# A change to a kernel

A Trainium2 kernel in raw Bass. Each change is traced through the code before it is run; then its result is given, and at the end why.

## The inputs

The reference program's inputs, by name, type and shape:

~~~text
x: float32 [32, 128, 512]
cond_1024: float32 [32, 512]
L0_cond_Wx: float32 [512, 2048]
L0_cond_Wh: float32 [512, 2048]
L0_cond_b: float32 [2048]
L1_cond_W_z: float32 [512, 512]
L1_cond_U_z: float32 [512, 512]
L1_cond_C_z: float32 [512, 512]
L1_cond_b_z: float32 [512]
L1_cond_W_r: float32 [512, 512]
L1_cond_U_r: float32 [512, 512]
L1_cond_C_r: float32 [512, 512]
L1_cond_b_r: float32 [512]
L1_cond_W: float32 [512, 512]
L1_cond_U: float32 [512, 512]
L1_cond_C: float32 [512, 512]
L1_cond_b: float32 [512]
~~~

## The kernel

This version passes the check below. Parts that the changes do not touch are left out, as marked.

~~~python
import concourse.bass as bass
from concourse import mybir
from contextlib import ExitStack
def lstm_then_gru(nc, x, cond, wx, wh, b0, w_z, u_z, c_z, b_z, w_r, u_r, c_r, b_r, w_h, u_h, c_h, b_h, out):
    f32 = mybir.dt.float32
    f16 = mybir.dt.float16
    bf16 = mybir.dt.bfloat16
    i32 = mybir.dt.int32
    ALU = mybir.AluOpType
    ACT = mybir.ActivationFunctionType
    AX = mybir.AxisListType
    B, T, D = x.shape
    P = 128
    K = D // P
    J = P // B
    GL, GG = 4, 3
    U = 8
    LAG = 1
    FL, F = 4, 8
    Q = 4
    NG = T // Q
    HI, LO = 0, 1
    PASSES = [(HI, HI), (HI, LO), (LO, HI)]
    FW = 28
    NL = 4
    SLAB = 2048
    assert T % U == 0 and J == K == 4 and U == 2 * Q and F == 2 * Q and FL == Q == NL and FW % Q == 0
    EXPONENT = 0x7F800000
    TOP = 14
    DOWN = 32
    LEAST = 2.0 ** (-2 * (16 + DOWN))
    HALF_BITS = float((129 + 2 * DOWN) << 22)
    def inverse_bits(n):
        return float((2 * 127 + n) << 23)
    def natural(a, t, count=Q):
        return a[:, t:t + count, :].rearrange("b t (k j p) -> j b (t k) p", k=K, j=J)
    with ExitStack() as ctx:
        def sbuf(name, shape, dt=f32):
            return ctx.enter_context(nc.sbuf_tensor(name, shape, dt))
        def psum(name, shape, dt=f32):
            return ctx.enter_context(nc.psum_tensor(name, shape, dt))
        def sem(name):
            return ctx.enter_context(nc.semaphore(name))
# ... lines 44 to 60 left out
        def a_x(r): return sc[:, r, 0:1]
        def a_h(r): return sc[:, r, 1:2]
        def r_l(r): return sc[:, r, 2:3]
        def a_y(r): return sc[:, r, 3:4]
        def a_g(r): return sc[:, r, 4:5]
        def r_g(r): return sc[:, r, 5:6]
        term0 = sbuf("term0", [P, GL, P])
        term1 = sbuf("term1", [P, GG * P])
        x_nat = sbuf("x_nat", [P, 2, Q * P])
        xT = sbuf("xT", [P, 2, Q * P])
        x2T = sbuf("x2T", [P, 2, 2, Q * P], f16)
# ... lines 72 to 103 left out
        h0_in = sem("h0_in")
        x_in = [sem(f"x_in{n}") for n in range(2)]
        wx_in = [sem(f"wx_in{k}") for k in range(K)]
        wh_in = [sem(f"wh_in{k}") for k in range(K)]
        w1_in = [sem(f"w1_in{g}") for g in range(GG)]
        u1_in = [sem(f"u1_in{g}") for g in range(GG)]
# ... lines 110 to 132 left out
        raw_x = sem("raw_x")
# ... lines 134 to 137 left out
        xT_done = sem("xT_done")
# ... lines 139 to 170 left out
        g_lo = sem("g_lo")
        oT_done = sem("oT_done")
        o_done = sem("o_done")
        y_nat_done = sem("y_nat_done")
        block = ctx.enter_context(nc.Block())
        T_WH, T_W_SQUARES, T_U_SQUARES, T_WU_SCALE = 1, 2, 3, 4
        HALVES = 2
        assert LAG == 1 and T_WU_SCALE + 5 == F + LAG
        def ticks(tick):
            for t in range(T + LAG):
                tick(t, t % U, t // U)
        def runs_lstm(t):
            return t < T
        def runs_gru(t):
            return t >= LAG
        def rows(j):
            return slice(B * j, B * j + B)
        def place(area, n):
            flat = area[:].rearrange("p a k n -> p (a k n)") if area is wh2 else area[:].rearrange("p a k g n -> p (a k g n)")
            return flat[:, 2 * SLAB * n:2 * SLAB * (n + 1)].bitcast(f32)
        def by_gate(value):
            return value.rearrange("p (k n) -> p k n", k=K)
        wx_raw = [place(wh2, k) for k in range(K)]
        wh_raw = [place(w12, 0), place(w12, 1), place(w12, 2), place(u12, 0)]
        w_raw = [stage[:, g, :] for g in range(GG)]
        u_raw = [stage[:, GG + g, :] for g in range(GG)]
        c_raw = [place(u12, 1), place(u12, 2), o_area[:].rearrange("p a r n -> p (a r n)")]
        l_squared = x2T[:].rearrange("p r a n -> p (r a n)")
        g_squared = o_nat.rearrange("p r n -> p (r n)").bitcast(f16)
        N2 = SLAB // 2
        wx_again = [stage[:, k, :] for k in range(K)]
        b11, b12 = stage[:, 0:2, 0:N2], stage[:, 0:2, N2:]
        b21, b22 = stage[:, 2:4, 0:N2], stage[:, 2:4, N2:]
        t1, t3, t4, t2 = b11, b12, b21, b22
        N_T1, N_T3, N_T2, N_T4 = range(4)
        def parts(slab):
            return stage[:, slab, :].bitcast(f16).rearrange("p (a k n) -> p a k n", a=2, k=2)
        t_parts = [parts(4), parts(5), parts(0), parts(1)]
        t_whole = [t1, t3, t2, t4]
        pre = stage[:, 2, :].rearrange("p (t n) -> p t n", t=NL)
        xs = stage[:, 3, 0:Q * P]
        xs2 = stage[:, 3, Q * P:3 * Q * P].bitcast(f16).rearrange("p (r a n) -> p r a n", r=2, a=2)
        def blocks(x_group):
            v = x_group.rearrange("p (m s h c) -> p m s h c", m=2, s=2, h=2)
            return [v[:, :, a, b, :] for a in range(2) for b in range(2)]
        def in_pairs(n):
            return xs[:, P * n:P * n + P].rearrange("p (m c) -> p m c", m=2)
        T_AGAIN, T_MADE = 9, 12
        QUARTERS = 4
        T_HIGH = {12: (0,), 13: (1,), 14: (2, 3), 15: (4, 5), 16: (6, 7), 18: (8, 9), 19: (10, 11), 20: (12, 13), 21: (14,), 22: (15,)}
        T_LOW = {13: (0,), 14: (1,), 15: (2,), 16: (3, 4), 17: (5, 6), 18: (7,), 19: (8,), 20: (9, 10), 21: (11, 12), 22: (13, 14), 23: (15,)}
        NG_W = FW // Q
        assert max(T_LOW) <= FW - 5
        def quarter(area, p):
            return area[:, p % QUARTERS // 2, N2 // 2 * (p % 2):N2 // 2 * (p % 2 + 1)]
        @block.sync
        def _(sp):
            def load(t, r):
                for j in range(J):
                    sp.dma_start(x_nat[rows(j), r, :].rearrange("b (n p) -> b n p", p=B), natural(x, t)[j]
                                 ).then_inc(x_in[r], 16)
            def load_gate(to, w, done):
                sp.dma_start(by_gate(to), w.rearrange("(k p) n -> p k n", p=P)).then_inc(done, 16)
            for j in range(J // 2):
                sp.dma_start(x_nat[rows(j), 0, :].rearrange("b (n p) -> b n p", p=B), natural(x, 0)[j]).then_inc(x_in[0], 16)
            for k in range(K):
                sp.dma_start(wx_raw[k], wx[P * k:P * k + P, :]).then_inc(wx_in[k], 16)
            for k in range(K):
                sp.dma_start(wh_raw[k], wh[P * k:P * k + P, :]).then_inc(wh_in[k], 16)
            load(Q, 1)
            for g, w in enumerate((w_z, w_r, w_h)):
                load_gate(w_raw[g], w, w1_in[g])
            for g, w in enumerate((c_z, c_r, c_h)):
                load_gate(c_raw[g], w, c1_in[g])
            for g, w in enumerate((u_z, u_r, u_h)):
                load_gate(u_raw[g], w, u1_in[g])
            def store(t, r, group):
                sp.wait_ge(o_done, group + 1)
                for j in range(J):
                    sp.dma_start(natural(out, t)[j], o_nat[rows(j), r, :].rearrange("b (n p) -> b n p", p=B)
                                 ).then_inc(out_done[r], 16)
            def tick(t, n, i):
                q, r = n % Q, n // Q
                group = 2 * i + r
                if q == 0 and (group + 2 < NG):
                    sp.wait_ge(xT_done, group + 1)
                    load(t + 2 * Q, r)
                if t == T_AGAIN:
                    sp.wait_ge(cand_ps, F - 1)
                    sp.wait_ge(w1_split, HALVES * GG)
                    sp.wait_ge(u1_split, HALVES * GG)
                    for k in range(K):
                        sp.dma_start(wx_again[k], wx[P * k:P * k + P, :]).then_inc(again_in, 16)
                if q == Q - 1 and group >= 1:
                    store(Q * (group - 1), 1 - r, group - 1)
            ticks(tick)
            r = (NG - 1) % 2
            for t, count, done in ((T - Q, Q - 1, NG), (T - 1, 1, NG + 1)):
                sp.wait_ge(o_done, done)
                c = P * (t % Q)
                for j in range(J):
                    sp.dma_start(natural(out, t, count)[j], o_nat[rows(j), r, c:c + P * count].rearrange("b (n p) -> b n p", p=B)
                                 ).then_inc(out_done[r], 16)
            for r in range(2):
                sp.wait_ge(out_done[r], 16 * J * (NG // 2 + 1 + r))
        @block.gpsimd
        def _(pool):
            for j in range(J):
                pool.dma_start(h_nat[rows(j), :].rearrange("b (k p) -> b k p", k=K), cond.rearrange("b (k j p) -> j b k p", k=K, j=J)[j]
                               ).then_inc(h0_in, 16)
            for j in range(J):
                pool.dma_start(term0[rows(j), :, :].rearrange("b g (k p) -> b (g k) p", k=K),
                               b0.rearrange("(o n j p) -> j o n p", o=1, n=GL * K, j=J)[j].to_broadcast([B, GL * K, B])
                               ).then_inc(bias0_in, 16)
            for g, b in enumerate((b_z, b_r, b_h)):
                for j in range(J):
                    pool.dma_start(term1[rows(j), P * g:P * g + P].rearrange("b (k p) -> b k p", k=K),
                                   b.rearrange("(o k j p) -> j o k p", o=1, k=K, j=J)[j].to_broadcast([B, K, B])
                                   ).then_inc(bias1_in, 16)
            for r in range(2):
                pool.sem_inc(out_done[r], 16 * J)
            def add_out(s, m, group):
                pool.wait_ge(gT_done, s + 1)
                r, q = m // Q, m % Q
                if q == 0 and (s >= 2 * Q):
                    pool.wait_ge(o_done, group - 1)
                nc.gpsimd.tensor_tensor(oT[:, r, q, :], yT[:, q, :], gT[:, m % 2, :], ALU.add).then_inc(oT_done, 1)
            def make_t(n, k):
                to, of, less = ((t1, b12, b11), (t3, b22, b12), (t2, b22, t1), (t4, b21, t2))[n]
                if 2 * n + k >= 2:
                    pool.wait_ge(t_made, 2 * n + k - 1)
                nc.gpsimd.tensor_tensor(to[:, k, :], of[:, k, :], less[:, k, :], ALU.subtract).then_inc(t_made, 1)
            def make_s(r, group):
                a11, a12, a21, a22 = blocks(xT[:, r, :])
                s1, s2, s3, s4 = (in_pairs(m) for m in range(4))
                before = 4 * (group - NG_W)
                pool.wait_ge(xT_done, group + 1)
                if group > NG_W:
                    pool.wait_ge(xs_lo, group - NG_W)
                else:
                    pool.wait_ge(t_split, 4 * QUARTERS)
                nc.gpsimd.tensor_tensor(s1, a21, a22, ALU.add).then_inc(xs_done, 1)
                nc.gpsimd.tensor_tensor(s3, a11, a21, ALU.subtract).then_inc(xs_done, 1)
                pool.wait_ge(xs_done, before + 1)
                nc.gpsimd.tensor_tensor(s2, s1, a11, ALU.subtract).then_inc(xs_done, 1)
                pool.wait_ge(xs_done, before + 3)
                nc.gpsimd.tensor_tensor(s4, a12, s2, ALU.subtract).then_inc(xs_done, 1)
            def tick(t, n, i):
                q, r = n % Q, n // Q
                group = 2 * i + r
                if T_MADE <= t < T_MADE + 8:
                    if t == T_MADE:
                        pool.wait_ge(again_in, 16 * K)
                    pool.wait_ge(g_done, t - LAG + 1)
                    make_t((t - T_MADE) // 2, t % 2)
                if t > LAG:
                    m = (n - LAG - 1) % U
                    add_out(t - LAG - 1, m, (t - LAG - 1) // Q)
                if runs_lstm(t):
                    pool.wait_ge(hT_done, t + 1)
                    if q == 0:
                        pool.wait_ge(xT_done, group + 1)
                    if Q <= t < F + Q:
                        pool.wait_ge(zr_ps, t - Q + 1)
                        pool.wait_ge(oT_done, t - Q + 1)
                    nc.gpsimd.tensor_tensor(yT[:, q, :], xT[:, r, P * q:P * q + P], hT[:, n % 2, :], ALU.add
                                            ).then_inc(yT_done, 1)
                if F <= t < T:
                    pool.wait_ge(yT_done, t + 1)
                    pool.wait_ge(scg_done, group + 1)
                    nc.gpsimd.tensor_scalar(y_scaled[:, n % 2, :], yT[:, q, :], a_y(r), None, ALU.mult
                                            ).then_inc(y_scaled_done, 1)
                    pool.wait_ge(y_hi, t + 1 - F)
                    nc.gpsimd.tensor_tensor(y2T[:, q, LO, :], y_scaled[:, n % 2, :], y2T[:, q, HI, :], ALU.subtract
                                            ).then_inc(y_lo, 1)
                if q == Q - 1 and NG_W <= group + 2 < NG:
                    make_s(r, group + 2)
                if t == T - 1:
                    pool.wait_ge(h_done, T)
                    nc.gpsimd.tensor_tensor(y_nat[:], x_nat[:, r, P * q:P * q + P], h_nat[:], ALU.add).then_inc(y_nat_done, 1)
            ticks(tick)
        @block.scalar
        def _(act):
            for j in range(J // 2, J):
                act.dma_start(x_nat[rows(j), 0, :].rearrange("b (n p) -> b n p", p=B), natural(x, 0)[j]).then_inc(x_in[0], 16)
            act.wait_ge(zeroed, 1)
            nc.scalar.activation(col["dummy"], col["dummy"], ACT.Sigmoid).then_inc(table_up, 1)
            def total(squared, value, n, done):
                nc.scalar.activation(squared, value, ACT.Square, scale=2.0 ** -DOWN, accum_out=sums[:, n:n + 1]).then_inc(done, 1)
            def hi_part(w2, value, scale, done):
                nc.scalar.mul(w2, value, scale).then_inc(done, 1)
            def wx_squared(k):
                act.wait_ge(wx_in[k], 16)
                if k > 0:
                    act.wait_ge(wx_squares, k)
                total(l_squared, wx_raw[k], k, wx_squares)
            def wh_squared(k):
                act.wait_ge(wh_in[k], 16)
                if k == 0:
                    act.wait_ge(wx_squares, K)
                else:
                    act.wait_ge(wh_squares, k)
                total(l_squared, wh_raw[k], K + k, wh_squares)
            def wx_high(k):
                hi_part(wx2[:, HI, k, :], wx_raw[k], col["a_wx"], wx_hi)
            def wh_high(k):
                hi_part(wh2[:, HI, k, :], wh_raw[k], col["a_wh"], wh_hi)
            def w_squared(g):
                act.wait_ge(w1_in[g], 16)
                if g == 0:
                    act.wait_ge(cond_ps, 1)
                else:
                    act.wait_ge(w1_squares, g)
                total(g_squared, w_raw[g], 2 * K + g, w1_squares)
            def u_squared(g):
                act.wait_ge(u1_in[g], 16)
                if g == 0:
                    act.wait_ge(w1_squares, GG)
                else:
                    act.wait_ge(u1_squares, g)
                total(g_squared, u_raw[g], 2 * K + GG + g, u1_squares)
            def w_high(g):
                hi_part(w12[:, HI, :, g, :], by_gate(w_raw[g]), col["a_w"], w1_hi)
            def u_high(g):
                hi_part(u12[:, HI, :, g, :], by_gate(u_raw[g]), col["a_u"], u1_hi)
            def t_high(p):
                n = p // QUARTERS
                act.wait_ge(t_made, 2 * n + 1 + p % QUARTERS // 2)
                if n == N_T2:
                    act.wait_ge(t_split, QUARTERS + QUARTERS // 2)
                if n == N_T4:
                    act.wait_ge(t_split, 2 * QUARTERS)
                hi_part(quarter(t_parts[n][:, HI], p), quarter(t_whole[n], p), col["a_wx"], t_hi)
            for k in range(K):
                wx_squared(k)
            wh_squared(0)
            act.wait_ge(wx_scale, 1)
            wx_high(1)
            wx_high(2)
            wh_squared(1)
            def after_state(t):
                if t == 0:
                    wh_squared(2)
                    wh_squared(3)
                if t == T_WH:
                    wx_high(3)
                    act.wait_ge(wh_scale, 1)
                    act.wait_ge(gates_ps, 2)
                    act.wait_ge(wx_split, 2)
                    wh_high(0)
                    wh_high(1)
                    wh_high(2)
                if t == T_W_SQUARES:
                    w_squared(0)
                if t == T_U_SQUARES:
                    u_squared(0)
                if t == T_WU_SCALE + 1:
                    w_high(2)
                if t == T_WU_SCALE + 2:
                    u_high(2)
            def after_cand(t):
                if t == T_WH:
                    wh_high(3)
                if t == T_W_SQUARES:
                    w_squared(1)
                    w_squared(2)
                if t == T_U_SQUARES:
                    u_squared(1)
                    u_squared(2)
                if t == T_WU_SCALE:
                    act.wait_ge(w1_scale, 1)
                    act.wait_ge(gates_ps, FL)
                    act.wait_ge(wh_split, HALVES * K)
                    w_high(0)
                    w_high(1)
                if t == T_WU_SCALE + 1:
                    act.wait_ge(u1_scale, 1)
                    u_high(0)
                    u_high(1)
            def tick(t, n, i):
                s, q, r = t - LAG, n % Q, n // Q
                group = 2 * i + r
                if runs_lstm(t):
                    act.wait_ge(tg_sum, t + 1)
                    nc.scalar.activation(tg_cell[:, 0:P], gates[:, 3 * P:4 * P], ACT.Tanh)
                    act.wait_ge(ifo_sum, t + 1)
                    nc.scalar.activation(ifo, ifo, ACT.Sigmoid).then_inc(ifo_done, 1)
                    act.wait_ge(cell_done, t + 2)
                    nc.scalar.activation(tanh_c[:], cell, ACT.Tanh).then_inc(tanh_c_done, 1)
                if t > T_MADE and t in T_HIGH:
                    t_high(T_HIGH[t][0])
                if t == T_WH:
                    after_state(t)
                if runs_gru(t):
                    act.wait_ge(zr_sum, s + 1)
                    nc.scalar.activation(zr[:], zr[:], ACT.Sigmoid).then_inc(zr_done, 1)
                if FL - 1 <= t < T - 1:
                    act.wait_ge(hT_done, t + 1)
                    if (n + 1) % Q == 0:
                        act.wait_ge(scl_done, group + 2)
                    nc.scalar.mul(h2T[:, HI, :], hT[:, n % 2, :], a_h((n + 1) % U // Q)).then_inc(h_hi, 1)
                if F <= t < T:
                    act.wait_ge(y_scaled_done, t + 1 - F)
                    if t >= F + Q:
                        act.wait_ge(zr_ps, t - Q + 1)
                    nc.scalar.copy(y2T[:, q, HI, :], y_scaled[:, n % 2, :]).then_inc(y_hi, 1)
                if (q == 1 and 0 < group < NG_W - 1) or t == 2:
                    act.wait_ge(xT_done, group + 2)
                    act.wait_ge(scl_done, group + 2)
                    if t >= 2 * Q:
                        act.wait_ge(gates_ps, t - 1)
                    nc.scalar.mul(x2T[:, 1 - r, HI, :], xT[:, 1 - r, :], a_x(1 - r)).then_inc(x_hi, 1)
                if t == T_MADE:
                    t_high(T_HIGH[t][0])
                elif len(T_HIGH.get(t, ())) > 1:
                    t_high(T_HIGH[t][1])
                if t != T_WH:
                    after_state(t)
                if runs_gru(t):
# ... lines 490 to 506 left out
        def _(dve):
# ... lines 508 to 515 left out
            def link(instruction):
                links[0] += 1
                instruction.then_inc(link_done, 1)
                dve.wait_ge(link_done, links[0])
            def inverse(to, of, n):
                return nc.vector.tensor_scalar(to.bitcast(i32), of.bitcast(i32), -1.0, inverse_bits(n), ALU.mult, ALU.add)
            def power(to, of):
                return nc.vector.tensor_scalar(to.bitcast(i32), of.bitcast(i32), EXPONENT, None, ALU.bitwise_and)
            def weight_scale(n, first, count, name, done):
                dve.wait_ge(squares_ps, min(n + 1, 3))
                to = powers[:, n:n + 1]
                link(nc.vector.tensor_reduce(to, ps_squares[:, first:first + count], AX.X, ALU.add))
                link(nc.vector.tensor_scalar(to, to, LEAST, None, ALU.max))
                link(power(to, to))
                link(nc.vector.tensor_scalar(to.bitcast(i32), to.bitcast(i32), 0.5, HALF_BITS, ALU.mult, ALU.add))
                link(power(to, to))
                inverse(col[name], to, TOP).then_inc(done, 1)
                dve.wait_ge(done, 1)
            def common(n, w):
                link(nc.vector.tensor_tensor(col["larger"], powers[:, n:n + 1], powers[:, n + 1:n + 2], ALU.max))
                link(inverse(col["inv_larger"], col["larger"], 0))
                nc.vector.tensor_scalar(undo[:, w:w + 1], col["larger"], 2.0 ** (-2 * TOP), None, ALU.mult)
                link(nc.vector.tensor_scalar(factors[:, n:n + 2], powers[:, n:n + 2], col["inv_larger"], None, ALU.mult))
            def hi_part(hi, value, scale):
                return nc.vector.tensor_scalar(hi, value, scale, None, ALU.mult)
            def lo_part(lo, value, scale, hi):
                return nc.vector.scalar_tensor_tensor(lo, value, scale, hi, ALU.mult, ALU.subtract)
            def undone(to, ps, scale, term):
                return nc.vector.scalar_tensor_tensor(to, ps, scale, term, ALU.mult, ALU.add)
            def lstm_scales(r, group):
                dve.wait_ge(bound_ps, group)
                t0, t1, a = (base[:, r, c:c + 1] for c in range(3))
                if group < NG_W:
                    nc.vector.tensor_scalar(t0, ps_bound[:, r:r + 1], 1.0, None, ALU.add).then_inc(base_done, 1)
                else:
                    nc.vector.tensor_scalar(t0, ps_bound[:, r:r + 1], 1.0, 4.0, ALU.add, ALU.mult).then_inc(base_done, 1)
                dve.wait_ge(base_done, 3 * group - 2)
                power(t1, t0).then_inc(base_done, 1)
                dve.wait_ge(base_done, 3 * group - 1)
                inverse(a, t1, TOP).then_inc(base_done, 1)
                dve.wait_ge(base_done, 3 * group)
                nc.vector.tensor_scalar(sc[:, r, 0:2], factors[:, 0:2], a, None, ALU.mult)
                nc.vector.tensor_scalar(sc[:, r, 2:3], undo[:, 0:1], t1, None, ALU.mult).then_inc(scl_done, 1)
            def gru_scales(r, group):
                nc.vector.tensor_scalar(sc[:, r, 3:5], factors[:, 2:4], base[:, r, 2:3], None, ALU.mult)
                nc.vector.tensor_scalar(r_g(r), undo[:, 1:2], base[:, r, 1:2], None, ALU.mult).then_inc(scg_done, 1)
            def largest(r):
                nc.vector.tensor_reduce(raw[:, r:r + 1], x_nat[:, r, :], AX.X, ALU.max, apply_absolute_value=True
                                        ).then_inc(raw_x, 1)
            def turn(r):
                nc.vector.transpose(xT[:, r, :], x_nat[:, r, :]).then_inc(xT_done, 1)
            dve.wait_ge(x_in[0], 16 * J)
            turn(0)
            dve.wait_ge(h0_in, 16 * J)
            nc.vector.transpose(h0T[:], h_nat[:]).then_inc(h0T_done, 1)
            def wx_low(k):
                lo_part(wx2[:, LO, k, :], wx_raw[k], col["a_wx"], wx2[:, HI, k, :]).then_inc(wx_split, 1)
            def wh_low(k, half):
                dve.wait_ge(wh_hi, k + 1)
                c = slice(SLAB // HALVES * half, SLAB // HALVES * (half + 1))
                lo_part(wh2[:, LO, k, c], wh_raw[k][:, c], col["a_wh"], wh2[:, HI, k, c]).then_inc(wh_split, 1)
            def w_low(g, half):
                dve.wait_ge(w1_hi, g + 1)
                k = slice(K // HALVES * half, K // HALVES * (half + 1))
                lo_part(w12[:, LO, k, g, :], by_gate(w_raw[g])[:, k], col["a_w"], w12[:, HI, k, g, :]).then_inc(w1_split, 1)
            def u_low(g, half):
                dve.wait_ge(u1_hi, g + 1)
                k = slice(K // HALVES * half, K // HALVES * (half + 1))
                lo_part(u12[:, LO, k, g, :], by_gate(u_raw[g])[:, k], col["a_u"], u12[:, HI, k, g, :]).then_inc(u1_split, 1)
            def t_low(p):
                n = p // QUARTERS
                dve.wait_ge(t_hi, p + 1)
                lo_part(quarter(t_parts[n][:, LO], p), quarter(t_whole[n], p), col["a_wx"], quarter(t_parts[n][:, HI], p)
                        ).then_inc(t_split, 1)
            weight_scale(0, 0, K, "a_wx", wx_scale)
            link(hi_part(wx2[:, HI, 0, :], wx_raw[0], col["a_wx"]))
            wx_low(0)
            dve.wait_ge(wx_hi, 1)
            wx_low(1)
            dve.wait_ge(bias0_in, 16 * J)
            def after_sums(t):
                if t == T_WH:
                    weight_scale(1, K, K, "a_wh", wh_scale)
            def after_state(t):
                if t == 0:
                    dve.wait_ge(wx_hi, 2)
                    wx_low(2)
                    dve.wait_ge(x_in[1], 16 * J)
                    largest(1)
                if t == T_WH:
                    common(0, 0)
                    turn(1)
                    lstm_scales(1, 1)
                    dve.wait_ge(wx_hi, 3)
                    wx_low(3)
                    wh_low(0, 0)
                    wh_low(0, 1)
                    wh_low(1, 0)
                    dve.wait_ge(bias1_in, 16 * GG * J)
                    dve.wait_ge(cond_ps, 1)
                    link(nc.vector.tensor_tensor(term1[:], ps_c[:, 0:GG * P], term1[:], ALU.add))
            def after_cell(t):
                if t == T_WU_SCALE + 2:
                    w_low(1, 1)
                if t == T_WU_SCALE + 3:
                    u_low(0, 0)
                if t == T_WU_SCALE + 4:
                    u_low(1, 1)
                    u_low(2, 0)
                if t in T_LOW:
                    t_low(T_LOW[t][-1])
            def after_keep(t):
                if t == T_WH + 1:
                    wh_low(2, 1)
                if t == T_WU_SCALE:
                    weight_scale(2, 2 * K, GG, "a_w", w1_scale)
                if t == T_WU_SCALE + 1:
                    w_low(0, 0)
                if t == T_WU_SCALE + 2:
                    w_low(2, 0)
                if t == T_WU_SCALE + 3:
                    u_low(0, 1)
                if t == T_WU_SCALE + 4:
                    u_low(2, 1)
            def after_cand(t):
                if t == T_WH:
                    wh_low(1, 1)
                    wh_low(2, 0)
                if t == T_WH + 1:
                    wh_low(3, 0)
                    wh_low(3, 1)
                if t == T_WU_SCALE:
                    weight_scale(3, 2 * K + GG, GG, "a_u", u1_scale)
                    common(2, 1)
                if t == T_WU_SCALE + 1:
                    w_low(0, 1)
                    w_low(1, 0)
                if t == T_WU_SCALE + 2:
                    w_low(2, 1)
                if t == T_WU_SCALE + 3:
                    u_low(1, 0)
            H1, H2 = slice(0, 2 * P), slice(2 * P, 4 * P)
            def bias0(half):
                return term0[:].rearrange("p g c -> p (g c)")[:, half]
            def evict(n, u, to, ps, term):
                dve.wait_ge(seven_ps, 2 * (u - FW) + n)
                undone(to, ps, r_l(u // Q % 2), term).then_inc(evicted, 1)
            def first_out(u):
                evict(1, u, pre[:, u % NL, H1], ps_l[(u + 1) % NL][:, H2], bias0(H1))
            def fifth_out(u):
                evict(2, u, pre[:, (u + 1) % NL, H2], ps_fifth[:, H1], bias0(H2))
            def sixth_out(u):
                dve.wait_ge(evicted, 2 * (u - FW) + 2)
                evict(3, u, pre[:, u % NL, H2], ps_l[(u + 1) % NL][:, H2], pre[:, (u + 1) % NL, H2])
            def seventh_out(u):
                evict(4, u, pre[:, (u + 1) % NL, H1], ps_l[(u + 1) % NL][:, H2], bias0(H1))
            def new_state(t, n):
                dve.wait_ge(tanh_c_done, t + 1)
                nc.vector.tensor_tensor(h_nat[:], gates[:, 2 * P:3 * P], tanh_c[:], ALU.mult).then_inc(h_done, 1)
                dve.wait_ge(h_done, t + 1)
                if t >= 2:
                    dve.wait_ge(yT_done, t - 1)
                nc.vector.transpose(hT[:, n % 2, :], h_nat[:]).then_inc(hT_done, 1)
            def turn_out(r, group, count=Q):
                dve.wait_ge(oT_done, Q * group + count)
                nc.vector.transpose(o_nat[:, r, 0:P * count], oT[:, r, 0:count].rearrange("p t c -> p (t c)")).then_inc(o_done, 1)
            def tick(t, n, i):
                s, q, r = t - LAG, n % Q, n // Q
                group = 2 * i + r
                m = (n - LAG) % U
                r_s = m // Q
# ... lines 687 to 700 left out
                if q == 0 and NG_W <= group + 1 < NG:
                    lstm_scales(1 - r, group + 1)
                if q == 1 and NG_W <= group + 1 < NG:
                    dve.wait_ge(x_hi, group + 1)
                    lo_part(x2T[:, 1 - r, LO, :], xT[:, 1 - r, :], a_x(1 - r), x2T[:, 1 - r, HI, :]).then_inc(x_lo, 1)
                if q == 2 and NG_W <= group + 2 < NG:
                    dve.wait_ge(x_in[r], 16 * J * (i + 2))
                    largest(r)
                if q == 3 and group >= 1 and t < T:
                    dve.wait_ge(out_done[1 - r], 16 * J * ((group - 1) // 2 + 1))
# ... lines 711 to 718 left out
                after_cell(t)
                if t == T_WH:
                    new_state(t, n)
                    after_state(t)
# ... lines 723 to 725 left out
                if gru:
# ... lines 727 to 729 left out
                    undone(zr[:], ps_g[s % 2][:, 0:2 * P], r_g(r_s), term1[:, 0:2 * P]).then_inc(zr_sum, 1)
                if lstm and t != T_WH:
                    new_state(t, n)
                if gru:
# ... lines 734 to 746 left out
                if FL - 1 <= t < T - 1:
# ... lines 748 to 750 left out
                    lo_part(h2T[:, LO, :], hT[:, n % 2, :], a_h(r_h), h2T[:, HI, :]).then_inc(h_lo, 1)
                if t != T_WH:
                    after_state(t)
                if gru:
# ... lines 755 to 757 left out
                if q == 0 and 0 < group < NG_W - 1:
                    if t >= Q:
                        dve.wait_ge(yT_done, t)
                    turn(1 - r)
                    lstm_scales(1 - r, group + 1)
                if q == 3 and NG_W <= group + 2 < NG:
                    dve.wait_ge(yT_done, t + 1)
# ... lines 765 to 775 left out
                if q == 3 and group + 2 < NG_W:
                    dve.wait_ge(x_in[r], 16 * J * (i + 2))
                    largest(r)
                if gru:
                    if s > 0:
# ... lines 781 to 808 left out
        def _(pe):
            by_pass = [(a, b, k) for a, b in PASSES for k in range(K)]
            def product(bank, c0, c1, moving, still, first, last, opens, closes, steps=by_pass):
                for a, b, k in steps[first:last]:
                    for j in range(J):
                        mm = nc.tensor.matmul(bank[B * j:B * j + B, c0:c1].rearrange("p (n c) -> p n c", c=B),
                                              still(a, k), moving(b, k, j),
                                              start=opens and (a, b, k) == steps[0],
                                              stop=closes and (a, b, k) == steps[-1], skip_group_check=True)
                return mm
            def as_given(bank, c0, still, weights, chunk, opens, closes):
                for j in range(J):
                    mm = nc.tensor.matmul(bank[rows(j), c0:c0 + weights.shape[1] // J].rearrange("p (n c) -> p n c", c=B),
                                          still[:, B * chunk:B * chunk + B],
                                          weights.rearrange("p (n j c) -> p j n c", j=J, c=B)[:, j],
                                          start=opens, stop=closes, skip_group_check=True)
                return mm
            def wx_of(b, k, j):
                return wx2[:, b, k, :].rearrange("p (n j c) -> p j n c", j=J, c=B)[:, j]
            def wh_of(b, k, j):
                return wh2[:, b, k, :].rearrange("p (n j c) -> p j n c", j=J, c=B)[:, j]
            def w_of(b, k, j):
                return w12[:, b, k, :, :].rearrange("p g (n j c) -> p j (g n) c", j=J, c=B)[:, j]
            def u_of(g0, g1):
                return lambda b, k, j: u12[:, b, k, g0:g1, :].rearrange("p g (n j c) -> p j (g n) c", j=J, c=B)[:, j]
            def x_of(r, q):
                return lambda a, k: x2T[:, r, a, P * q + B * k:P * q + B * k + B]
            def y_of(q):
                return lambda a, k: y2T[:, q, a, B * k:B * k + B]
            def state_of(s2T):
                return lambda a, k: s2T[:, a, B * k:B * k + B]
            HALF, WAIT = 6, 8
            END = len(by_pass)
            def bound(r, group):
                pe.wait_ge(raw_x, group)
                for j in range(J):
                    mm = nc.tensor.matmul(ps_bound[rows(j), r:r + 1], ones16[:], raw[:, r:r + 1], start=True, stop=True)
                mm.then_inc(bound_ps, 1)
            def squares(first, count):
                nc.tensor.matmul(ps_squares[:, first:first + count], ones[:], sums[:, first:first + count],
                                 start=True, stop=True).then_inc(squares_ps, 1)
            def gate_as_given(bank, g, still, raw_weights, chunks, opens, closes):
                for k in chunks:
                    mm = as_given(bank, P * g, still, by_gate(raw_weights)[:, k, :], k, opens and (g, k) == (0, 0), closes and k == K - 1)
                return mm
            FOURTH = 3
            halves = [(a, b, k) for a, b in PASSES for k in range(K // 2)]
            def seventh(bank, half, operand, weights, opens, first=0, last=len(halves)):
                for a, b, k in halves[first:last]:
                    for j in range(J):
                        mm = nc.tensor.matmul(bank[rows(j), 2 * P * half:2 * P * half + 2 * P].rearrange("p (n c) -> p n c", c=B),
                                              operand(a, k),
                                              weights(b, k).rearrange("p (n j c) -> p j n c", j=J, c=B)[:, j],
                                              start=opens and (a, b, k) == halves[0], stop=(a, b, k) == halves[-1],
                                              skip_group_check=True)
                return mm
            def a_of(r, q, half):
                return lambda a, k: x2T[:, r, a, P * q + B * (2 * half + k):P * q + B * (2 * half + k) + B]
            def s_of(r, n, m):
                c = P * (n - 1) + P // 2 * m
                return lambda a, k: xs2[:, r, a, c + B * k:c + B * k + B]
            def b_of(half, columns):
                return lambda b, k: wx2[:, b, 2 * half + k, N2 * columns:N2 * columns + N2]
            def t_of(n):
                return lambda b, k: t_parts[n][:, b, k, :]
            pe.wait_ge(zeroed, 3)
            pe.wait_ge(xT_done, 1)
            for k in range(K):
                pe.wait_ge(wx_in[k], 16)
                for t in range(FL - 1):
                    as_given(ps_l[t], 0, xT[:, 0, P * t:P * t + P], wx_raw[k], k, k == 0, False)
            pe.wait_ge(wx_squares, K)
            squares(0, K)
            def go_on(count):
                product(ps_l[0], 0, GL * P, wx_of, x_of((NG - 1) % 2, Q - 1), 0, count, True, False)
            def tick(t, n, i):
                s, q, r = t - LAG, n % Q, n // Q
                group = 2 * i + r
                lstm, gru = runs_lstm(t), runs_gru(t)
                if lstm and t < FL:
                    pe.wait_ge(hT_done if t > 0 else h0T_done, max(t, 1))
                    state = hT[:, (t - 1) % 2, :] if t > 0 else h0T[:]
                    for k in range(K):
                        if t == 0:
                            pe.wait_ge(wh_in[k], 16)
                        done = as_given(ps_l[t], 0, state, wh_raw[k], k, False, k == K - 1)
                    done.then_inc(gates_ps, 1)
                    if t == 0:
                        for k in range(K):
                            as_given(ps_l[FL - 1], 0, xT[:, 0, P * (FL - 1):P * FL], wx_raw[k], k, k == 0, False)
                elif lstm:
                    if t == FL:
                        pe.wait_ge(wh_split, HALVES * K)
                    if t >= FW and q % 2 == 1:
                        pe.wait_ge(evicted, 2 * (t - FW) + 2)
                    pe.wait_ge(h_hi, t + 1 - FL)
                    product(ps_l[t % NL], 0, GL * P, wh_of, state_of(h2T), 0, WAIT, False, False)
                    pe.wait_ge(h_lo, t + 1 - FL)
                    product(ps_l[t % NL], 0, GL * P, wh_of, state_of(h2T), WAIT, END, False, True).then_inc(gates_ps, 1)
                if t == T_WH:
                    pe.wait_ge(wh_squares, K)
                    squares(K, K)
                    bound(1, 1)
                m = t - 1
                if 0 <= m < T and m >= 2:
                    pe.wait_ge(cand_sum, m - 1)
                if 0 <= m < F:
                    pe.wait_ge(yT_done, m + 1)
                    for g in range(GG):
                        if m == 0:
                            pe.wait_ge(w1_in[g], 16)
                        gate_as_given(ps_g[m % 2], g, yT[:, m % Q, :], w_raw[g], (0, 1), True, False)
                elif F <= m < T:
                    if m == F:
                        pe.wait_ge(w1_split, HALVES * GG)
                    pe.wait_ge(y_hi, m + 1 - F)
                    product(ps_g[m % 2], 0, GG * P, w_of, y_of(m % Q), 0, HALF, True, False)
                if 0 <= m < F:
                    for g in range(GG):
                        done = gate_as_given(ps_g[m % 2], g, yT[:, m % Q, :], w_raw[g], (2, 3), False, m == 0)
                    if m == 0:
                        done.then_inc(zr_ps, 1)
                elif F <= m < T:
                    pe.wait_ge(y_lo, m + 1 - F)
                    product(ps_g[m % 2], 0, GG * P, w_of, y_of(m % Q), HALF, END, False, False)
                if t == 1:
                    pe.wait_ge(wh_scale, 1)
                    for g in range(GG):
                        pe.wait_ge(c1_in[g], 16)
                        done = gate_as_given(ps_c, g, h0T, c_raw[g], range(K), True, True)
                    done.then_inc(cond_ps, 1)
                if t == T:
                    go_on(3)
                recurs = gru and s > 0
                if recurs and s < F:
                    pe.wait_ge(gT_done, s)
                    for g in (0, 1):
                        if s == 1:
                            pe.wait_ge(u1_in[g], 16)
                        done = gate_as_given(ps_g[s % 2], g, gT[:, (s - 1) % 2, :], u_raw[g], range(K), False, g == 1)
                    done.then_inc(zr_ps, 1)
                elif recurs:
                    if s == F:
                        pe.wait_ge(u1_split, HALVES * (GG - 1))
                    pe.wait_ge(g_hi, s - F + 1)
                    product(ps_g[s % 2], 0, 2 * P, u_of(0, 2), state_of(g2T), 0, WAIT, False, False)
                    pe.wait_ge(g_lo, s - F + 1)
                    product(ps_g[s % 2], 0, 2 * P, u_of(0, 2), state_of(g2T), WAIT, END, False, True).then_inc(zr_ps, 1)
                if FL - 1 <= t < FW - 1:
                    if t == FL - 1:
                        pe.wait_ge(wx_split, K)
                    pe.wait_ge(ifo_sum, t + 2 - NL)
                    if q == Q - 1:
                        pe.wait_ge(x_lo, group + 1)
                    product(ps_l[(t + 1) % NL], 0, GL * P, wx_of, x_of((n + 1) % U // Q, (n + 1) % Q), 0, END, True, False)
                if t == T_WU_SCALE:
                    pe.wait_ge(w1_squares, GG)
                    pe.wait_ge(u1_squares, GG)
                    squares(2 * K, 2 * GG)
                if q % 2 == 0:
                    if FW <= t < T:
                        pe.wait_ge(evicted, 2 * (t - FW) + 3)
                        seventh(ps_l[(t + 1) % NL], 1, s_of(r, 3, q // 2), t_of(N_T3), False).then_inc(seven_ps, 1)
                    if FW <= t + 2 < T:
                        u, v = t + 2, t + 3
                        ru, qu = u // Q % 2, u % Q
                        if qu == 0:
                            pe.wait_ge(xs_lo, u // Q - NG_W + 1)
                        seventh(ps_l[v % NL], 0, a_of(ru, qu + 1, 1), t_of(N_T4), False, FOURTH)
                        seventh(ps_l[v % NL], 1, a_of(ru, qu, 0), b_of(0, 0), False).then_inc(seven_ps, 1)
                        if u > FW:
                            pe.wait_ge(evicted, 2 * (u - FW) - 2)
# ... lines 981 to 1019 left out
_INS = ['x', 'cond_1024', 'L0_cond_Wx', 'L0_cond_Wh', 'L0_cond_b',
# ... lines 1021 to 1023 left out
def kernel(**inputs):
# ... lines 1025 to 1030 left out
    for name in _INS:
        a = _np.ascontiguousarray(inputs[name])
        arrays[f"in_{name}_dram"] = a
        args.append(nc.dram_tensor(f"in_{name}_dram", a.shape, _mybir.dt.from_np(a.dtype), kind="ExternalInput").ap())
    shape = inputs['x'].shape
    out = nc.dram_tensor("out_0_dram", shape, _mybir.dt.float32, kind="ExternalOutput").ap()
# ... lines 1037 to 1040 left out
~~~

## The check

Each version is built for the chip and then run in the instruction-level simulator with its race detector on. The run must end, and the outputs must be finite and agree with the reference within bounds. A version can fail by a data race, a semaphore race, a deadlock, NaN or inf, wrong values, a read of memory that it has not written, or a refusal by the build. The simulator fills memory that was never written with NaN and refuses most reads of bytes that still belong to an earlier tile.

## Change 1, to the kernel above

~~~diff
--- before.py
+++ after.py
@@ -237,7 +237,6 @@
                 sp.dma_start(wx_raw[k], wx[P * k:P * k + P, :]).then_inc(wx_in[k], 16)
             for k in range(K):
                 sp.dma_start(wh_raw[k], wh[P * k:P * k + P, :]).then_inc(wh_in[k], 16)
-            load(Q, 1)
             for g, w in enumerate((w_z, w_r, w_h)):
                 load_gate(w_raw[g], w, w1_in[g])
             for g, w in enumerate((c_z, c_r, c_h)):
@@ -278,6 +277,7 @@
             for j in range(J):
                 pool.dma_start(h_nat[rows(j), :].rearrange("b (k p) -> b k p", k=K), cond.rearrange("b (k j p) -> j b k p", k=K, j=J)[j]
                                ).then_inc(h0_in, 16)
+            pool.wait_ge(wh_in[0], 16)
             for j in range(J):
                 pool.dma_start(term0[rows(j), :, :].rearrange("b g (k p) -> b (g k) p", k=K),
                                b0.rearrange("(o n j p) -> j o n p", o=1, n=GL * K, j=J)[j].to_broadcast([B, GL * K, B])
@@ -410,6 +410,8 @@
             wh_squared(1)
             def after_state(t):
                 if t == 0:
+                    for j in range(J):
+                        act.dma_start(x_nat[rows(j), 1, :].rearrange("b (n p) -> b n p", p=B), natural(x, Q)[j]).then_inc(x_in[1], 16)
                     wh_squared(2)
                     wh_squared(3)
                 if t == T_WH:
@@ -600,12 +602,11 @@
                 if t == 0:
                     dve.wait_ge(wx_hi, 2)
                     wx_low(2)
+                if t == T_WH:
+                    common(0, 0)
                     dve.wait_ge(x_in[1], 16 * J)
                     largest(1)
-                if t == T_WH:
-                    common(0, 0)
                     turn(1)
-                    lstm_scales(1, 1)
                     dve.wait_ge(wx_hi, 3)
                     wx_low(3)
                     wh_low(0, 0)
@@ -614,6 +615,8 @@
                     dve.wait_ge(bias1_in, 16 * GG * J)
                     dve.wait_ge(cond_ps, 1)
                     link(nc.vector.tensor_tensor(term1[:], ps_c[:, 0:GG * P], term1[:], ALU.add))
+                if t == T_WH + 1:
+                    lstm_scales(1, 1)
             def after_cell(t):
                 if t == T_WU_SCALE + 2:
                     w_low(1, 1)
@@ -908,6 +911,7 @@
                 if t == T_WH:
                     pe.wait_ge(wh_squares, K)
                     squares(K, K)
+                if t == T_WH + 1:
                     bound(1, 1)
                 m = t - 1
                 if 0 <= m < T and m >= 2:
~~~

### Trace

1. The hunks, in order.
   - SP loses `load(Q, 1)`: four DMAs into `x_nat[:,1]`, each adding 16 to `x_in[1]`.
   - Pool waits `wh_in[0]` at 16 between the `h_nat` loads and the bias loads.
   - ACT issues the four `x_nat[:,1]` DMAs in `after_state(0)`.
   - DVE moves `x_in[1]` wait and `largest(1)` from t=0 to t=1, between `common(0, 0)` and `turn(1)`. `lstm_scales(1, 1)` moves to `after_state(2)`.
   - PE moves `bound(1, 1)` from tick 1 to tick 2, where it touches `ps_bound`, `raw_x` and `bound_ps`.

2. Does the new ACT load move the same bytes under the same count? The removed helper ran four transfers of `natural(x, t)[j]` into `rows(j)`; the new lines do so with t=Q and r=1. Plain HWDGE copies may come from ACT. Four increments of 16 give 64, and DVE waits `16 * J` = 64.

3. Can SP's refill of slot 1 fill that count or overwrite unread data? At t=4, group 1, SP first does `sp.wait_ge(xT_done, group + 1)`, that is 2. `turn(1)` brings it to 2, and DVE runs it after the 64 wait and after issuing `largest(1)`. Both read `x_nat[:,1]` on a strict FIFO. The refill cannot issue before the first 64 arrived, so the slot and its semaphore stay ordered.

4. Can Pool's new wait close a circle? SP issues all `wx` and `wh` loads with no wait in front, so `wh_in[0]` reaches 16 whatever Pool does. DVE waits `bias0_in` before its ticks; the bias DMAs follow. The `out_done` increments are only later. This wait resolves.

5. DVE at t=1: `new_state(1)` raises `hT_done` to 2, then `common`, the `x_in[1]` wait, `largest(1)` (`raw_x`=1), `turn(1)`. ACT issued the load in tick 0, before any t=1 work. The later `cond_ps` wait needs PE tick 1, which no longer contains `bound`. No dependence points back to a later tick here.

6. PE tick 2: gates need `hT_done` 2, then `bound` waits `raw_x` 1. Both precede DVE's read of `ps_c` into `term1`, so `bound` may write while that read runs. If `ps_bound` shared `ps_c`'s bank this would be a collision, as the Trainium skill's PSUM page puts the limit at bank and quadrant, not address. The allocations are left out. In the passing version, however, PE tick 1 writes `ps_c` after `bound` with only `wh_scale` and `c1_in` waits, while DVE reads `ps_bound` in `lstm_scales(1, 1)` after `wh_scale`; nothing orders the two. A shared bank would already collide there. Likewise `bound` directly followed `squares(K, K)` while DVE read `ps_squares`. The indication is separate banks.

7. Does DVE's later read of `ps_bound` at t=2 meet a new PE writer? After `bound`, PE goes to `ps_g[1]`, then in tick 3 to `ps_l` banks and `ps_g[0]`. `ps_g[1]` could already overlap the old read, since DVE raised `hT_done` 2 before that read. The `ps_l` products open all 512 columns. `squares(2 * K, 2 * GG)` is at tick 4, whose gates need `h_hi`/`h_lo` from state 3 onward, after DVE's t=2 work. Nothing new is found.

8. ACT at t=2 waits `scl_done` at `group + 2` = 2 before `x_hi`. `lstm_scales(1, 1)` adds one; the other must come from an omitted line, unchanged. Is there a cycle with DVE's later placement? In DVE tick 2, `tg_sum`, `ifo_sum`, `zr_sum` and `new_state(2)` precede `after_state(2)`. ACT's matching `ifo_done`, `tanh_c_done` and `zr_done` precede its `scl_done` wait. PE's `bound` precedes the zr products and needs only t=1 work. DVE then reaches `lstm_scales`, waits `bound_ps` 1 and releases ACT.

9. Two parts are omitted: DVE lines 734 to 746, before `after_state`, and the early `x_lo` split. A wait before `after_state` on t=2's `x_hi` or candidate tanh would block. No printed line puts one there.

10. Scale data: `factors` and `undo` come from `common` at t=1, with the final `link` wait after them. Inside `lstm_scales` the `base_done` waits at 1, 2, 3 order each step. `sc[:,1]` is first needed by ACT behind `scl_done`, and `r_l(1)` only at t=4. PE needs `x_lo` 1 at the end of tick 3, so one tick remains.

11. Weighing: the riskiest access is `bound`'s write beside DVE's `ps_c` read, and step 6 argues those banks apart. The risk of a circle at t=2 rests on the omitted lines alone; the printed order lets `lstm_scales` run first. The values are unchanged, merely later. The forecast is a pass.

Verdict before the run: it passes the check (chance of passing: 84 in 100).

### Result

The version passed the check. It also gave the right result on a Trainium2 chip.

## Why change 1 passed

A near version failed with a data race:

~~~text
RaceCondition: Single-core race (core 0)
WRITE(x_nat) without proper synchronization with prior op READ(x_nat) which is DVE instruction #43, but this WRITE is only synchronized with DVE instructions through #42. The current op is SDMA packets on HWDGE queue of SP (qSPDynamicHW) engines 0,1,2,3,4,5,6,7,8,9,10,11,12,13,14,15 (#23 on engine 0).
Prior Instruction I-4358 : DVE TensorReduce out=[dt.bfloat16@raw_set+1:[[2, 128], [1, 1]]] in=[dt.float32@x_nat_set+512:[[1024, 128], [1, 512]]] op=AluOpType.max axis=AxisListType.X apply_absolute_value=True  update:S[raw_x]++1
[cut]
~~~

From that version to this one:

~~~diff
--- before.py
+++ after.py
@@ -606,6 +606,6 @@
                     common(0, 0)
                     dve.wait_ge(x_in[1], 16 * J)
+                    largest(1)
                     turn(1)
-                    largest(1)
                     dve.wait_ge(wx_hi, 3)
                     wx_low(3)
~~~

The place most easily broken is the reuse of `x_nat[:, 1]`. At t=4 (group 1, r=1) SP waits only `sp.wait_ge(xT_done, group + 1)`, that is 2, and then `load(t + 2 * Q, r)` overwrites the slot. The count reaches 2 when `turn(1)` completes.

The change moves `largest(1)` from tick 0 into tick 1. There it stands directly before `turn(1)`, so SP's wait covers both DVE reads. The rule has two sources: the Trainium skill states that VectorE's queue is strict FIFO, and the message counts a wait on a DVE instruction as covering DVE instructions up to it.

The near version issued `turn(1)` first. Its message says the SP write was synchronised with DVE only through #42, while the `TensorReduce` with `apply_absolute_value=True` reading `x_nat_set+512` was #43. The 512 elements place it in slot 1. Likely #42 is `turn(1)` and the write is the t=4 refill. That reduction updates `raw_x`, for which SP never waits.

The passing kernel had the same protection, with `largest(1)` in tick 0 and `turn(1)` in tick 1. The delayed scale chain also resolves: at tick 2 `bound(1, 1)` needs `raw_x` from tick 1, and `lstm_scales(1, 1)` waits on `bound_ps`.

The trace in hindsight. No step's conclusion proves false here. Step 6 undercounts the waits between `bound` and the `ps_c` writes in the passing version: PE also waits `yT_done` at 1 and `w1_in` there, though neither orders those writes after DVE's read of `ps_bound`.

Step 3 decided the case: it took `xT_done` at 2 as covering `largest(1)` because that is issued before `turn(1)`, exactly the order the near version lacked. Step 11 nevertheless ranked the PSUM access of step 6 as riskiest; the near version's failure was in `x_nat`.

Step 6 inferred separate banks from unordered accesses in the passing version, with the allocations left out. Step 8 relied on an omitted source for one `scl_done` increment and on omitted DVE waits; step 9 said so for lines 734 to 746, but the left-out lines 687 to 700, 711 to 718, 723 to 725, 727 to 729 and 748 to 750 also stand before `after_state` in DVE's tick; and step 10's "only at t=4" for `r_l(1)` also rests on left-out lines. The simulator pass settles that no race or deadlock arose there in that run; the chip result separately shows a correct output.

To carry over. When a reader of a double-buffered slot is moved, check that it still stands before the instruction whose semaphore releases the slot to the refilling DMA. On VectorE's FIFO queue, a wait on that release does not cover a read issued after it.
